# A change to a kernel

A Trainium2 kernel in raw Bass. Each change is traced through the code before it is run; then its result is given, and at the end why.

## The inputs

The reference program's inputs, by name, type and shape:

~~~text
x: float32 [2, 2048, 512]
cond_1024: float32 [2, 512]
itok_BxS_2_50255: int32 [2, 2048]
L0_cond_W: float32 [512, 1024]
L0_cond_b: float32 [512]
L0_cond_alpha: float32 [512]
L1_cond_time_maa_k: float32 [512]
L1_cond_time_maa_r: float32 [512]
L1_cond_w_recept: float32 [512, 512]
L1_cond_w_key: float32 [16, 512, 1024]
L1_cond_w_value: float32 [16, 1024, 512]
L2_cond_W_z: float32 [512, 512]
L2_cond_U_z: float32 [512, 512]
L2_cond_C_z: float32 [512, 512]
L2_cond_b_z: float32 [512]
L2_cond_W_r: float32 [512, 512]
L2_cond_U_r: float32 [512, 512]
L2_cond_C_r: float32 [512, 512]
L2_cond_b_r: float32 [512]
L2_cond_W: float32 [512, 512]
L2_cond_U: float32 [512, 512]
L2_cond_C: float32 [512, 512]
L2_cond_b: float32 [512]
L3_cond_base_layer: float32 [512, 512]
L3_cond_w1: float32 [512, 512]
L3_cond_b1: float32 [512]
L3_cond_w2: float32 [512, 8192]
L3_cond_b2: float32 [8192]
L3_cond_ln_g: float32 [512]
L3_cond_ln_b: float32 [512]
~~~

## The kernel

This version passes the check below. Parts that the changes do not touch are left out, as marked.

~~~python
# ... lines 1 to 5 stand in the diff
I32 = mybir.dt.int32
ALU = mybir.AluOpType
ACT = mybir.ActivationFunctionType
AX_X = mybir.AxisListType.X
P = 128
B = 2
T = 2048
D = 512
NG = 4
KC = D // P
S = KC * B
TC = 256
NCH = T // TC
TOKC = TC * B
U = 32
G = 16
NM = 4
CM = NCH // NM
SPAN = T // NM
NI = SPAN // U
R, Z, H, L = range(4)
E = 16
F = 1024
FC = F // P
CAP = B * T // E
PASSES = CAP // P
FH = F // 512
NTOK = B * T
NT = NTOK // P
Q = NT // B // NM
TPC = TOKC // P
TH = TC // P
RANK = 8
LN_EPS = 1e-5
NPIECE = 2 * D * RANK // D
OT = (NM - 1) * SPAN // NI
ADAPT_AT = 8
HASH = 5099 % E
def clear_semaphores(nc, sems):
    with nc.Block() as block:
        @block.vector
        def _(dve):
            for sem in sems:
                dve.sem_clear(sem)
def grouped(t):
    return t.rearrange("p (c b) -> p c b", b=B)
def turned(t, s):
    return t[:, 0:P].rearrange("p (c r) -> p c r", c=KC)[:, :, B * s:B * s + B]
def at(ring, n):
    return ring[:, :, B * n:B * n + B]
def load_leaky(sp, k, dram):
    sp.dma_start(k.wz, dram["wz"]).then_inc(k.leaky_in, 16)
    sp.dma_start(k.wh, dram["wh"]).then_inc(k.leaky_in, 16)
    sp.dma_start(k.alpha[:], dram["alpha"]).then_inc(k.leaky_in, 16)
def load_gru(sp, k, dram):
    for g in range(3):
        sp.dma_start(k.wg[:, g], dram["wg"][g]).then_inc(k.gru_in, 16)
    for g in range(3):
        sp.dma_start(k.ug[:, g], dram["ug"][g]).then_inc(k.gru_in, 16)
# ... lines 65 to 76 stand in the diff
                             start=False, stop=(q == KC - 1), tile_position=(0, 32 * j), skip_group_check=True)
    return last
def project(pe, bank, w, x, q):
    for j in range(NG):
        last = pe.matmul(bank[32 * j:32 * j + B * G, 0:P], x[:, q, :], w[:, q, j * P:(j + 1) * P],
                         start=False, stop=(q == KC - 1), tile_position=(0, 32 * j), skip_group_check=True)
    return last
def chunk_steps(a, c):
    return a[:, bass.ds(c * (TC * S) + S, TC * S)].rearrange("p (t c b) -> p t c b", c=KC, b=B)
def minus_previous(dve, dx, k, now, c):
    dve.tensor_tensor(dx[:, 0], k.before[:, bass.ds(c * S, S)].rearrange("p (c b) -> p c b", b=B), now[:, 0], ALU.subtract)
    return dve.tensor_tensor(dx[:, 1:TC], now[:, 0:TC - 1], now[:, 1:TC], ALU.subtract)
def conditioning(nc, k, dram):
    with ExitStack() as ctx:
        sb = lambda n, s, d=F32: ctx.enter_context(nc.sbuf_tensor(n, s, d))
        sems = []
        def sem(n):
            sems.append(ctx.enter_context(nc.semaphore(n)))
            return sems[-1]
        cw = sb("cond_w", [P, 3, KC, D])
        cond_rows = sb("cond_rows", [P, KC, G, B])
        w1 = sb("ada_w1", [P, KC, KC, P])
        lnb = sb("ln_gb1", [P, 3, KC])
        ones = sb("ones", [P, P])
        cen = sb("centred", [P, S])
        sq = sb("squares", [P, S])
        st = sb("stats", [P, 8])
        ae = sb("ada", [P, S])
        hp = sb("hidden_pre", [P, S])
        hid = k.hidden
        loads = sem("c_loads")
        v, pes, acts = sem("c_dve"), sem("c_pe"), sem("c_act")
        bank = k.banks
        block = ctx.enter_context(nc.Block())
        @block.sync
        def _(sp):
            sp.dma_start(k.A[:, 0:S], dram["cond"]).then_inc(loads, 16)
            sp.dma_start(lnb[:], dram["lnb"]).then_inc(loads, 16)
            sp.dma_start(k.bias[:], dram["bias"]).then_inc(loads, 16)
            sp.dma_start(w1[:], dram["w1"]).then_inc(loads, 16)
            for g in range(3):
                sp.dma_start(cw[:, g], dram["cg"][g]).then_inc(loads, 16)
            for c in range(NCH):
                sp.dma_start(k.A[:, S + c * TC * S:S + (c + 1) * TC * S],
                             dram["x"][:, c * TC * S:(c + 1) * TC * S]).then_inc(k.x_loaded, 16)
        @block.vector
        def _(dve):
# ... lines 124 to 131 left out
            step(dve.tensor_copy(st[:, 0:2], bank[0][:, 0:2]))
            step(dve.tensor_scalar(st[:, 2:4], st[:, 0:2], 1.0 / D, None, ALU.mult))
            for b in range(B):
                step(dve.tensor_scalar(grouped(cen[:])[:, :, b], grouped(k.A[:, 0:S])[:, :, b], st[:, 2 + b:3 + b], None, ALU.subtract))
            step(dve.tensor_tensor(sq[:], cen[:], cen[:], ALU.mult))
            dve.wait_ge(pes, 2)
            step(dve.tensor_scalar(st[:, 4:6], bank[1][:, 0:2], 1.0 / D, LN_EPS, ALU.mult, ALU.add))
            dve.wait_ge(acts, 1)
            step(dve.reciprocal(st[:, 6:8], st[:, 0:2]))
            for b in range(B):
                step(dve.tensor_scalar(grouped(ae[:])[:, :, b], grouped(cen[:])[:, :, b], st[:, 6 + b:7 + b], None, ALU.mult))
            for b in range(B):
                step(dve.tensor_tensor(grouped(ae[:])[:, :, b], grouped(ae[:])[:, :, b], lnb[:, 0, :], ALU.mult))
            for b in range(B):
                step(dve.tensor_tensor(grouped(ae[:])[:, :, b], grouped(ae[:])[:, :, b], lnb[:, 1, :], ALU.add))
            step(dve.tensor_copy(cond_rows[:], grouped(k.A[:, 0:S]).unsqueeze(2).to_broadcast([P, KC, G, B])))
            dve.wait_ge(pes, 3)
            for b in range(B):
                step(dve.tensor_tensor(grouped(hp[:])[:, :, b], grouped(bank[5][:, 0:S])[:, :, b], lnb[:, 2, :], ALU.add))
            for g in range(3):
                dve.wait_ge(pes, 4 + g)
                step(dve.tensor_tensor(k.bias[:, g, :], bank[2 + g][:, 0:P], k.bias[:, g, :], ALU.add))
            step(dve.memset(k.A[:, (T + 1) * S:(T + 1) * S + 2 * G * S], 0.0))
        @block.scalar
        def _(act):
            act.wait_ge(v, 7)
            act.activation(st[:, 0:2], st[:, 4:6], ACT.Sqrt).then_inc(acts, 1)
# ... lines 159 to 161 left out
        def _(pe):
# ... lines 163 to 168 left out
            cond = grouped(k.A[:, 0:S])
            over_features(bank[0][:, 0:2], lambda c: ones[:], lambda c: cond[:, c, :]).then_inc(pes, 1)
            pe.wait_ge(v, 6)
            over_features(bank[1][:, 0:2], lambda c: ones[:], lambda c: grouped(sq[:])[:, c, :]).then_inc(pes, 1)
            pe.wait_ge(v, 14)
            for o in range(KC):
                last = over_features(bank[5][:, o * B:(o + 1) * B], lambda c: w1[:, c, o, :], lambda c: grouped(ae[:])[:, c, :])
            last.then_inc(pes, 1)
            pe.wait_ge(v, 15)
            for g in range(3):
                for q in range(KC):
                    for j in range(NG):
                        last = pe.matmul(bank[2 + g][32 * j:32 * j + B * G, 0:P], cond_rows[:, q].rearrange("p s b -> p (s b)"), cw[:, g, q, j * P:(j + 1) * P],
# ... lines 182 to 184 left out
def routing(nc, k, dram):
    with ExitStack() as ctx:
        sb = lambda n, s, d=F32: ctx.enter_context(nc.sbuf_tensor(n, s, d))
# ... lines 188 to 202 left out
        keep = sb("keep", [P, NT])
# ... lines 204 to 207 left out
        pairs = sb("pairs_f", [1, 2 * NM])
# ... lines 209 to 229 left out
        def _(dve):
# ... lines 231 to 238 left out
            step(dve.tensor_scalar(ei[:], ei[:], HASH, None, ALU.mult))
# ... lines 240 to 249 left out
            while d < NT:
                step(dve.tensor_copy(run[1 - a][:, 0:d], run[a][:, 0:d]))
                step(dve.tensor_tensor(run[1 - a][:, d:NT], run[a][:, d:NT], run[a][:, 0:NT - d], ALU.add))
# ... lines 253 to 255 left out
            def place(out, before):
                step(dve.tensor_tensor(before[:], before[:], within, ALU.add))
                step(dve.tensor_tensor(before[:], before[:], hot[:], ALU.mult))
                step(dve.tensor_reduce(out[:], before[:], AX_X, ALU.add))
            step(dve.tensor_tensor(run[a][:], run[a][:], tot[:], ALU.subtract))
            place(pos, run[a])
            step(dve.tensor_scalar(keep[:], pos[:], float(CAP), None, ALU.is_le))
# ... lines 263 to 266 left out
            while d < Q:
                step(dve.tensor_copy(tiles(run[1 - a])[:, :, 0:d], tiles(run[a])[:, :, 0:d]))
                step(dve.tensor_tensor(tiles(run[1 - a])[:, :, d:Q], tiles(run[a])[:, :, d:Q], tiles(run[a])[:, :, 0:Q - d], ALU.add))
                a = 1 - a
                d *= 2
            for q in range(Q):
                step(dve.tensor_tensor(tiles(run[1 - a])[:, NM:2 * NM, q], tiles(run[a])[:, NM:2 * NM, q], tiles(run[a])[:, 0:NM, Q - 1], ALU.add))
            step(dve.tensor_copy(run[1 - a][:, 0:NT // B], run[a][:, 0:NT // B]))
            a = 1 - a
            step(dve.tensor_tensor(run[a][:], run[a][:], tot[:], ALU.subtract))
            place(rank, run[a])
            step(dve.tensor_scalar(late[:], rank[:], float(P), None, ALU.is_gt))
            step(dve.tensor_scalar(slot[:], ef[:], float(P), -1.0, ALU.mult, ALU.add))
            step(dve.tensor_tensor(slot[:], slot[:], rank[:], ALU.add))
            step(dve.tensor_scalar(dif[:], late[:], float((E - 1) * P), None, ALU.mult))
            step(dve.tensor_tensor(slot[:], slot[:], dif[:], ALU.add))
            dve.tensor_tensor(late[:], late[:], keep[:], ALU.mult).then_inc(late_made, 1)
            step(dve.tensor_tensor(dif[:], slot[:], trash[:], ALU.subtract))
            step(dve.tensor_tensor(dif[:], dif[:], keep[:], ALU.mult))
            step(dve.tensor_tensor(dif[:], dif[:], trash[:], ALU.add))
            step(dve.tensor_copy(k.put[:], dif[:]))
            step(dve.tensor_scalar(slot[:], slot[:], -float(E * CAP), None, ALU.add))
            step(dve.tensor_tensor(slot[:], slot[:], keep[:], ALU.mult))
            step(dve.tensor_scalar(slot[:], slot[:], float(E * CAP), None, ALU.add))
            step(dve.tensor_copy(k.get[:], slot[:]))
            dve.wait_ge(late_counted, 1)
            step(dve.tensor_reduce(pairs[:].rearrange("p (b m) -> p b m", b=B),
                                   k.banks[2][0:1, 0:NT].rearrange("p (b m q) -> p b m q", b=B, m=NM), AX_X, ALU.add))
            step(dve.tensor_tensor(pairs[:, 0:NM], pairs[:, 0:NM], pairs[:, NM:2 * NM], ALU.add))
            step(dve.tensor_scalar(pairs[:, 0:NM], pairs[:, 0:NM], 1.0, None, ALU.min))
            step(dve.tensor_scalar(pairs[:, 0:NM], pairs[:, 0:NM], float(E // 2), float(E // 2), ALU.mult, ALU.add))
            step(dve.tensor_copy(k.pairs[:], pairs[:, 0:NM]))
        @block.tensor
        def _(pe):
            pe.wait_ge(made, 7)
            pe.wait_ge(v, 7)
            flat = hot[:].rearrange("p n e -> p (n e)")
            pe.matmul(k.banks[0][:, :], upto[:], flat, start=True, stop=True)
            pe.matmul(k.banks[1][:, :], ones[:], flat, start=True, stop=True).then_inc(counted, 1)
            pe.wait_ge(late_made, 1)
            pe.matmul(k.banks[2][:, 0:NT], ones[:], late[:], start=True, stop=True).then_inc(late_counted, 1)
    clear_semaphores(nc, sems)
assert NPIECE == NI
assert OT * NI == (NM - 1) * SPAN
def recurrences(nc, k, dram, leaky, gru, out=None):
    with_l, with_g = leaky is not None, gru is not None
    tag = k.next_run()
    with ExitStack() as ctx:
        sb = lambda n, s, d=F32: ctx.enter_context(nc.sbuf_tensor(n + tag, s, d))
        sems = []
        def sem(n):
            sems.append(ctx.enter_context(nc.semaphore(n + tag)))
            return sems[-1]
        ready = sem("s_ready")
        gates = with_g * [R, Z, H] + with_l * [L]
        bank = [[k.banks[2 * g], k.banks[2 * g + 1]] for g in range(4)]
# ... lines 323 to 338 stand in the diff
        warm = sb("warm", [P, D], BF16)
        opened = sem("s_opened")
        adapter = with_l and not with_g
        if adapter:
            w2 = sb("ada_w2", [P, KC, D])
            b2 = sb("ada_b2", [B, D])
            xw = sb("ada_xw", [B, D])
            zeros = sb("zeros", [P, D])
            zeros_made, zero_out, w2_in, xw_ps, xw_ready, xw_out = (sem("c_" + n) for n in (
                "zeros_made", "zero_out", "w2_in", "xw_ps", "xw_ready", "xw_out"))
        outputs = with_g and not with_l
        if outputs:
            o_sb = sb("out_early", [P, OT * S])
            early_ps, early_ready, early_stored = (sem("o_" + n) for n in ("early_ps", "early_ready", "early_stored"))
        def early_steps(i):
            return k.A[:, bass.ds(S + i * (OT * S), OT * S)].rearrange("p (t c b) -> p t c b", c=KC, b=B)
        block = ctx.enter_context(nc.Block())
        if outputs:
            @block.sync
            def _(sp):
                with sp.Fori(0, NI) as n:
                    sp.wait_ge(early_ready, n * KC + KC + 1)
                    sp.dma_start(out[:, bass.ds(n * (OT * S), OT * S)], o_sb[:]).then_inc(early_stored, 16)
                sp.wait_ge(early_stored, 16 * NI + 16)
        if adapter:
            @block.sync
            def _(sp):
                def load_piece(p):
                    sp.dma_start(w2[:], dram["w2"][:, bass.ds(p, 1)].rearrange("p o k n -> p (o k) n")).then_inc(w2_in, 16)
                    sp.dma_start(b2[:], dram["b2"][:, bass.ds(p * D, D)]).then_inc(w2_in, 16)
                def clear_slots(p):
                    for name in ("expert_in", "expert_out"):
                        sp.dma_start(dram[name][bass.ds(p * (2 * P), 2 * P), :].rearrange("(q p) d -> p q d", p=P),
                                     zeros[:].unsqueeze(1).to_broadcast([P, 2, D])).then_inc(zero_out, 16)
                load_piece(0)
                sp.wait_ge(zeros_made, 1)
                sp.dma_start(dram["expert_out"][E * CAP:E * CAP + 1, :], zeros[0:1, :]).then_inc(zero_out, 16)
                with sp.Fori(0, NPIECE - 1) as p:
                    clear_slots(p)
                    sp.wait_ge(xw_ready, p + 1)
                    sp.dma_start(dram["xw"][:, bass.ds(p, 1), :].rearrange("b o n -> b (o n)"), xw[:]).then_inc(xw_out, 16)
                    load_piece(p + 1)
                clear_slots(NPIECE - 1)
                sp.wait_ge(xw_ready, NPIECE)
                sp.dma_start(dram["xw"][:, NPIECE - 1, :], xw[:]).then_inc(xw_out, 16)
                sp.wait_ge(xw_out, 16 * NPIECE + 16)
                sp.wait_ge(zero_out, 16 * (2 * NPIECE + 1))
        def weights_are_in(engine):
            if with_l:
                engine.wait_ge(k.leaky_in, 16 * 3)
            if with_g:
                engine.wait_ge(k.gru_in, 16 * 6)
        @block.tensor
        def _(pe):
            weights_are_in(pe)
            pe.wait_ge(ready, 1)
            for n in range(8):
                last = pe.matmul(k.banks[n][:, :], warm[:, 0:P], warm[:, :], start=True, stop=True)
            last.then_inc(opened, 1)
            w_in = [k.wg[:, R], k.wg[:, Z], k.wg[:, H], k.wz] if with_g else [None, None, None, k.wz]
            def inputs(g, p):
                return xp_l[:, p] if g == L else xp_g[:, p]
            for g in gates:
                if g in (R, L):
                    pe.wait_ge(xp_g_in if g == R else xp_l_in, 1)
                pe.wait_ge(const_in[g], 1)
                for q in range(KC):
                    project(pe, bank[g][0], w_in[g], inputs(g, 0), q)
            with pe.Fori(0, NI) as i:
                for u in range(U):
                    st = i * U + u
# ... lines 410 to 417 stand in the diff
                    g, q = s // KC, s % KC
                    if g in gates:
                        if s == 0:
                            pe.wait_ge(xp_g_in, i * 2 + p + 2)
                        if s == L * KC:
                            pe.wait_ge(xp_l_in, i * 2 + p + 2)
                        if q == 0:
                            pe.wait_ge(const_in[g], i * 2 + p + 2)
                        project(pe, bank[g][1 - p], w_in[g], inputs(g, 1 - p), q)
                    if with_g:
                        pe.wait_ge(rh_ready, st + 1)
                        matvec(pe, bank[H][p], k.ug[:, H], rh[:, :, 0:B * (s + 1)]).then_inc(h_ps, 1)
                    if with_l and with_g:
                        pe.wait_ge(l_h, st + 1)
                        matvec(pe, bank[L][p], k.wh, k.h_leaky[:, :, state_window(u)]).then_inc(l_ps, 1)
                    if adapter and u // KC == ADAPT_AT // KC:
                        q = u % KC
                        if q == 0:
                            pe.wait_ge(w2_in, 32 * i + 32)
                        last = pe.matmul(k.banks[0][0:B, :], grouped(k.hidden[:])[:, q, :], w2[:, q, :], start=(q == 0), stop=(q == KC - 1))
                        if q == KC - 1:
                            last.then_inc(xw_ps, 1)
                    elif outputs and u % (2 * KC) < KC:
                        o = u // (2 * KC)
                        if u % KC == 0:
                            pe.wait_ge(early_ready, i * KC + o + 1)
                        for n in range(2 * (u % KC), 2 * (u % KC) + 2):
                            b, q = n // KC, n % KC
                            last = pe.matmul(k.banks[7][:, b * OT:(b + 1) * OT], k.layer[:, b, q, o * P:(o + 1) * P],
                                             early_steps(i)[:, :, q, b], start=(n == 0), stop=(q == KC - 1), skip_group_check=True)
                        if u % KC == KC - 1:
                            last.then_inc(early_ps, 1)
                    elif not (with_l and with_g):
                        for _ in range(3):
                            pe.matmul(k.banks[2 if with_l else 6][0:B, :], warm[:, 0:B], warm[:, :], start=True, stop=True)
        @block.scalar
        def _(act):
            weights_are_in(act)
            act.wait_ge(opened, 1)
            def begin(g, p):
                act.activation(bank[g][p][:, 0:P], k.bias[:, g, :], ACT.Copy).then_inc(const_in[g], 1)
            for g in gates:
                begin(g, 0)
            if with_g:
                begin(R, 1)
            with act.Fori(0, NI) as i:
                for u in range(U):
                    st = i * U + u
                    p, s = u // G, u % G
                    if with_g:
# ... lines 468 to 498 stand in the diff
                pool.sem_inc(g_added, 2)
# ... lines 500 to 506 stand in the diff
                    begun = i * U + p * G + 1
                    if with_g:
                        wait_alone(k, pool, r_ps, begun)
                        stage(xp_g[:, p], gru, i, p + 2).then_inc(xp_g_in, 1)
                    if with_l:
# ... lines 512 to 523 stand in the diff
                dve.sem_inc(early_ready, 1)
                dve.sem_inc(early_stored, 16)
            if adapter:
                dve.memset(zeros[:], 0.0).then_inc(zeros_made, 1)
                dve.sem_inc(xw_out, 16)
            if with_l:
                dve.wait_ge(k.leaky_in, 16 * 3)
                for b in range(B):
# ... lines 532 to 538 stand in the diff
                dve.tensor_copy(k.before[:, 0:S], k.A[:, 0:S])
                dve.tensor_copy(at(k.h_leaky, U), grouped(k.A[:, 0:S]))
            dve.memset(warm[:], 0.0).then_inc(ready, 1)
            dve.wait_ge(ready, 1)
            with dve.Fori(0, NI) as i:
                for u in range(U):
                    st = i * U + u
# ... lines 546 to 552 stand in the diff
                        dve.tensor_tensor(at(rh, s), gr[:], h, ALU.mult).then_inc(rh_ready, 1)
                        dve.wait_ge(z_ps, st + 1)
# ... lines 555 to 561 stand in the diff
                            if o == 0:
                                dve.wait_ge(early_stored, 16 * i + 16)
                            dve.wait_ge(early_ps, i * KC + o + 1)
                            dve.scalar_tensor_tensor(o_sb[:].rearrange("p (t c b) -> p b t c", c=KC, b=B)[:, :, :, o],
# ... lines 566 to 589 stand in the diff
                        dve.tensor_tensor(xw[:], k.banks[0][0:B, :], b2[:], ALU.add).then_inc(xw_ready, 1)
    clear_semaphores(nc, sems + with_l * [k.leaky_in] + with_g * [k.gru_in])
def experts(nc, k, dram, m, recept):
    tag = k.next_run()
    with ExitStack() as ctx:
        sb = lambda n, s, d=F32: ctx.enter_context(nc.sbuf_tensor(n + tag, s, d))
        sems = []
        def sem(n):
            sems.append(ctx.enter_context(nc.semaphore(n + tag)))
            return sems[-1]
        maa = sb("maa", [P, 2, KC])
        key, val = k.key, k.val
        w_in = [sem(f"m_w_in{s}") for s in range(2)]
        maa_in, recept_in, shifted, mixed, rows_t, rows_ready, idx_ready, rows_free, xr_mixed, r_ps, r_ready = (sem("m_" + n) for n in (
            "maa_in", "recept_in", "shifted", "mixed", "rows_t", "rows_ready", "idx_ready", "rows_free", "xr_mixed", "r_ps", "r_ready"))
        with ExitStack() as c1:
            dx = c1.enter_context(nc.sbuf_tensor("dx" + tag, [P, TC, KC, B], F32))
            xk = c1.enter_context(nc.sbuf_tensor("xk" + tag, [P, KC, B, TC], F32))
            wr = c1.enter_context(nc.sbuf_tensor("w_recept" + tag, [P, KC, KC, P], F32))
            xr = c1.enter_context(nc.sbuf_tensor("xr" + tag, [P, KC, TOKC], F32))
            rows = c1.enter_context(nc.sbuf_tensor("rows" + tag, [P, TPC, D], F32))
            put = [c1.enter_context(nc.sbuf_tensor(f"put{n}" + tag, [P, 1], I32)) for n in range(TPC)]
            block = c1.enter_context(nc.Block())
            @block.sync
            def _(sp):
                sp.dma_start(maa[:], dram["maa"]).then_inc(maa_in, 16)
                sp.dma_start(wr[:], dram["w_recept"]).then_inc(recept_in, 16)
                for s in range(2):
                    sp.dma_start(key[s][:], dram["w_key"][s]).then_inc(w_in[s], 16)
                    sp.dma_start(val[s][:], dram["w_value"][s]).then_inc(w_in[s], 16)
            @block.vector
            def _(dve):
                dve.wait_ge(maa_in, 16)
                dve.sem_inc(mixed, 1)
                with dve.Fori(0, CM) as c:
                    now = chunk_steps(k.A, m * CM + c)
                    dve.tensor_copy(k.before[:, bass.ds((m * CM + c + 1) * S, S)], k.A[:, bass.ds((m * CM + c + 1) * (TC * S), S)]).then_inc(shifted, 1)
                    minus_previous(dve, dx, k, now, m * CM + c).then_inc(shifted, 1)
                    dve.wait_ge(shifted, 2 * c + 2)
                    dve.wait_ge(rows_t, c * TPC + TPC)
                    for o in range(KC):
                        last = dve.scalar_tensor_tensor(xk[:, o].rearrange("p b t -> p t b"), dx[:, :, o, :], maa[:, 0, o:o + 1],
                                                 now[:, :, o, :], ALU.mult, ALU.add)
                    last.then_inc(mixed, 1)
# ... lines 634 to 638 left out
                    dve.wait_ge(r_ps, c * KC + KC)
                    for o in range(KC):
                        last = dve.scalar_tensor_tensor(xr[:, o].rearrange("p (t b) -> p t b", b=B), dx[:, :, o, :], maa[:, 1, o:o + 1],
                                                        now[:, :, o, :], ALU.mult, ALU.add)
# ... lines 643 to 645 left out
            def _(pe):
                pe.sem_inc(rows_t, TPC)
                pe.sem_inc(r_ps, KC)
                pe.wait_ge(recept_in, 16)
                with pe.Fori(0, CM) as c:
# ... lines 651 to 657 left out
                    for o in range(KC):
# ... lines 659 to 661 left out
                        last.then_inc(r_ps, 1)
            @block.scalar
            def _(act):
                act.sem_inc(rows_ready, TPC)
                act.sem_inc(r_ready, KC)
                with act.Fori(0, CM) as c:
# ... lines 668 to 671 left out
                    for o in range(KC):
                        act.wait_ge(r_ps, c * KC + o + 1 + KC)
                        act.activation(recept[:, bass.ds(c, 1), o].rearrange("p c t b -> p (c t b)"), k.banks[4 + o][:, :], ACT.Sigmoid).then_inc(r_ready, 1)
            @block.gpsimd
            def _(pool):
                pool.sem_inc(rows_free, 1)
                with pool.Fori(0, CM) as c:
# ... lines 679 to 684 left out
                    pool.sem_inc(rows_free, 1)
        with ExitStack() as c2:
# ... lines 687 to 699 left out
            def pairs_of(engine):
                return engine.value_load(k.pairs[0:1, bass.ds(m, 1)], min_val=E // 2, max_val=PASSES * E // 2)
# ... lines 702 to 704 left out
            def _(sp):
                pairs = pairs_of(sp)
                for s in range(2):
                    sp.dma_start(xin[s][:], slots("expert_in", s)).then_inc(x_in[s], 16)
                with sp.Fori(0, pairs - 1) as i:
# ... lines 710 to 716 left out
            def _(pe):
                pairs = pairs_of(pe)
                with pe.Fori(0, pairs) as i:
# ... lines 720 to 745 left out
            def _(act):
                pairs = pairs_of(act)
                act.sem_inc(rel_ready, FH)
                with act.Fori(0, pairs) as i:
# ... lines 750 to 756 left out
                for s in range(2):
                    wait_alone(k, act, y_out[s], pairs * 16 + 16)
            @block.vector
            def _(dve):
                pairs = pairs_of(dve)
                dve.sem_inc(hid_ready, FH)
                dve.sem_inc(yo_ready, 1)
                for s in range(2):
                    dve.sem_inc(y_out[s], 16)
                with dve.Fori(0, pairs) as i:
                    for s in range(2):
# ... lines 768 to 770 left out
                        for h in range(FH):
                            dve.wait_ge(rel_ready, item * FH + h + 1 + FH)
                            dve.tensor_tensor(sq[h][:], rel[h][:], rel[h][:], ALU.mult).then_inc(sq_ready, 1)
# ... lines 774 to 780 left out
def combine(nc, k, dram, m, recept):
    tag = k.next_run()
    with ExitStack() as ctx:
        sb = lambda n, s, d=F32: ctx.enter_context(nc.sbuf_tensor(n + tag, s, d))
# ... lines 785 to 798 left out
        def _(dve):
# ... lines 800 to 803 left out
            for i in range(CM):
                for n in range(TPC):
# ... lines 806 to 810 left out
                    dve.tensor_tensor(ry[:, n], recept[:, i, :, h * P:(h + 1) * P, b],
                                      k.banks[i * TPC + n][:, :].rearrange("p (c t) -> p c t", c=KC), ALU.mult).then_inc(mulled, 1)
                    dve.wait_ge(mulled, done)
                    here = k.A[:, bass.ds(S + (m * CM + i) * (TC * S) + h * (P * S), P * S)].rearrange("p (t c b) -> p c t b", c=KC, b=B)[:, :, :, b]
                    dve.tensor_tensor(here, here, ry[:, n], ALU.add).then_inc(added, 1)
# ... lines 816 to 831 left out
def mixture(nc, k, dram, m):
    with nc.sbuf_tensor("recept" + k.next_run(), [P, CM, KC, TC, B], F32) as recept:
        experts(nc, k, dram, m, recept)
        combine(nc, k, dram, m, recept)
def adapted_layers(nc, k, dram):
    with ExitStack() as ctx:
# ... lines 838 to 854 left out
        def _(dve):
            dve.wait_ge(base_in, 16)
            for b in range(B):
                for c in range(KC):
                    dve.wait_ge(low_ps, b * KC + c + 1)
                    dve.tensor_tensor(k.layer[:, b, c, :], base[:, c, :], k.banks[b * KC + c][:, :], ALU.add).then_inc(added, 1)
    clear_semaphores(nc, [low_in, base_in, low_ps, added])
def adapted_output(nc, k, dram, out):
    with ExitStack() as ctx:
        sem = lambda n: ctx.enter_context(nc.semaphore(n))
        o_sb = [ctx.enter_context(nc.sbuf_tensor(f"out_sb{s}", [P, TC * S], F32)) for s in range(2)]
# ... lines 866 to 880 left out
        def _(dve):
            dve.sem_inc(out_ready, KC)
            dve.sem_inc(stored[0], 16)
            dve.sem_inc(stored[1], 16)
            with dve.Fori(0, CM // 2) as i:
                for s in range(2):
                    c = 2 * i + s
                    dve.wait_ge(stored[s], 16 * i + 16)
                    for o in range(KC):
                        dve.wait_ge(out_ps, c * KC + o + 1)
                        dve.scalar_tensor_tensor(o_sb[s][:].rearrange("p (t c b) -> p b t c", c=KC, b=B)[:, :, :, o],
                                                 chunk_steps(k.A, NCH - CM + c)[:, :, o, :].rearrange("p t b -> p b t"), 2.0,
                                                 k.banks[o][:, :].rearrange("p (b t) -> p b t", b=B), ALU.mult, ALU.add).then_inc(out_ready, 1)
        @block.sync
        def _(sp):
            with sp.Fori(0, CM // 2) as i:
                for s in range(2):
                    c = 2 * i + s
                    sp.wait_ge(out_ready, c * KC + 2 * KC)
                    sp.dma_start(out[:, bass.ds((NCH - CM + c) * (TC * S), TC * S)], o_sb[s][:]).then_inc(stored[s], 16)
            for s in range(2):
                sp.wait_ge(stored[s], 16 * (CM // 2) + 16)
class Kept:
    runs = 0
    def next_run(self):
        self.runs += 1
        return f"_run{self.runs}"
def cond_resid_program(nc, dram, out):
    dram["xw"] = nc.dram_tensor("adapter_rows", (B, NPIECE, D), F32, kind="Internal").ap()
    dram["expert_in"] = nc.dram_tensor("expert_in", (E * CAP + NTOK, D), F32, kind="Internal").ap()
    dram["expert_out"] = nc.dram_tensor("expert_out", (E * CAP + 1, D), F32, kind="Internal").ap()
    with ExitStack() as ctx:
        k = Kept()
        keep = lambda n, s, d=F32: ctx.enter_context(nc.sbuf_tensor(n, s, d))
        k.A = keep("acts", [P, (T + 1) * S + 2 * G * S])
        weights = keep("weights", [P, 2 * KC * F + 2 * FC * D])
        at = 0
        def part(pattern, **axes):
            nonlocal at
            size = 1
            for n in axes.values():
                size *= n
            at += size
            return weights[:, at - size:at].rearrange(pattern, **axes)
        k.wh = part("p (k n) -> p k n", k=KC, n=D)
        k.wz = part("p (k n) -> p k n", k=KC, n=D)
        k.ug = part("p (g k n) -> p g k n", g=3, k=KC, n=D)
        k.wg = part("p (g k n) -> p g k n", g=3, k=KC, n=D)
        at = 0
        k.key = [part("p (k n) -> p k n", k=KC, n=F) for _ in range(2)]
        k.val = [part("p (k n) -> p k n", k=FC, n=D) for _ in range(2)]
        k.alpha = keep("leaky_alpha", [P, KC])
        k.leaky_in = ctx.enter_context(nc.semaphore("leaky_in"))
        k.gru_in = ctx.enter_context(nc.semaphore("gru_in"))
        k.hidden = keep("hidden", [P, S])
# ... lines 936 to 942 stand in the diff
        k.pairs = keep("pairs", [1, NM], I32)
        k.banks = [ctx.enter_context(nc.psum_tensor(f"bank{n}", [P, 512], F32)) for n in range(8)]
        k.passed = ctx.enter_context(nc.semaphore("passed"))
        k.scattered = ctx.enter_context(nc.semaphore("scattered"))
        k.gathered = [[ctx.enter_context(nc.semaphore(f"gathered{i}_{n}")) for n in range(TPC)] for i in range(CM)]
        k.x_loaded = ctx.enter_context(nc.semaphore("x_loaded"))
        conditioning(nc, k, dram)
        routing(nc, k, dram)
        recurrences(nc, k, dram, 0, None)
        mixture(nc, k, dram, 0)
        with nc.Fori(1, NM) as m:
            recurrences(nc, k, dram, m, m - 1)
            mixture(nc, k, dram, m)
        k.layer = keep("layer", [P, B, KC, D])
        adapted_layers(nc, k, dram)
        recurrences(nc, k, dram, None, NM - 1, out)
        adapted_output(nc, k, dram, out)
def kernel(**inputs):
    import numpy as np
    import concourse.bacc as bacc
    from concourse.bass_utils import run_bass_kernel_spmd
    def features_first(a, *axes):
        a = np.ascontiguousarray(a)
        for ax in sorted((x % a.ndim for x in axes), reverse=True):
            s = a.shape
            a = a.reshape(s[:ax] + (4, 4, 32) + s[ax + 1:])
            a = np.moveaxis(a, ax + 1, ax)
            a = a.reshape(s[:ax] + (4, 128) + s[ax + 1:])
        return a
    def moving(w):
        return np.ascontiguousarray(features_first(w, 0).transpose(1, 0, 2))
    def stationary(w):
        return np.ascontiguousarray(features_first(w, 0, 1).transpose(1, 0, 2, 3))
    def vector(v):
        return features_first(v, 0).T
    def rows(v):
        return np.repeat(v.reshape(NG, P), P // NG, axis=0)
    a = {n: np.asarray(v) for n, v in inputs.items()}
    w0 = a["L0_cond_W"]
    x = features_first(a["x"], 2).transpose(3, 1, 2, 0)
    wk = features_first(a["L1_cond_w_key"], 1).transpose(0, 2, 1, 3)
    wv = features_first(a["L1_cond_w_value"], 2).reshape(E, FC, P, KC * P).transpose(0, 2, 1, 3)
    w2 = features_first(a["L3_cond_w2"], 0).reshape(KC, P, 2, KC, KC, 32, RANK)
    w2 = w2.transpose(1, 2, 6, 0, 4, 3, 5).reshape(P, NPIECE, KC, D)
    b2 = a["L3_cond_b2"].reshape(2, 4, 4, 32, RANK).transpose(0, 4, 2, 1, 3).reshape(1, NPIECE * D)
    arrays = {
        "x": x.reshape(P, T * S),
        "cond": features_first(a["cond_1024"], 1).transpose(2, 1, 0).reshape(P, S),
# ... lines 991 to 998 left out
        "ug": np.stack([moving(a["L2_cond_" + n]) for n in ("U_r", "U_z", "U")]),
# ... lines 1000 to 1010 left out
    dram = {n[3:]: nc.dram_tensor(n, v.shape, mybir.dt.from_np(v.dtype), kind="ExternalInput").ap() for n, v in arrays.items()}
    out = nc.dram_tensor("out", (P, T * S), F32, kind="ExternalOutput").ap()
    cond_resid_program(nc, dram, out)
    got = run_bass_kernel_spmd(nc, [arrays], core_ids=[0]).results[0]["out"]
    return np.ascontiguousarray(np.asarray(got).reshape(4, 32, T, KC, B).transpose(4, 2, 0, 3, 1).reshape(B, T, D))
~~~

## The check

Each version is built for the chip and then run in the instruction-level simulator with its race detector on. The run must end, and the outputs must be finite and agree with the reference within bounds. A version can fail by a data race, a semaphore race, a deadlock, NaN or inf, wrong values, a read of memory that it has not written, or a refusal by the build. The simulator fills memory that was never written with NaN and refuses most reads of bytes that still belong to an earlier tile.

## Change 1, to the kernel above

~~~diff
--- before.py
+++ after.py
@@ -1,5 +1,6 @@
 import concourse.bass as bass
 from concourse import mybir
+import math
 from contextlib import ExitStack
 F32 = mybir.dt.float32
 BF16 = mybir.dt.bfloat16
@@ -65,12 +66,19 @@
 def wait_alone(k, engine, sem, value):
     engine.wait_ge(sem, value)
     engine.sem_inc(k.passed, 1)
+def second(t):
+    return t.rearrange("p (c b e) -> p c b e", c=KC, e=2)[:, :, :, 1]
+def first(t):
+    return t.rearrange("p (c b e) -> p c b e", c=KC, e=2)[:, :, :, 0]
 def state_window(u):
     s = u % G
     first = U if u == 0 else u - s
     return slice(B * first, B * (first + s + 1))
+def gru_states(ring, u):
+    c = state_window(u)
+    return ring.rearrange("p (n c b e) -> p c n b e", c=KC, b=B, e=2)[:, :, c.start // B:c.stop // B, :, 1]
 def matvec(pe, bank, w, states):
-    m = states.shape[2]
+    m = math.prod(states.shape[2:])
     for q in range(KC):
         for j in range(NG):
             last = pe.matmul(bank[32 * j:32 * j + m, 0:P], states[:, q, :], w[:, q, j * P:(j + 1) * P],
@@ -323,16 +331,17 @@
         const_in = [sem(f"const_in{g}") if g in gates else None for g in range(4)]
         if with_l:
             leak = sb("leak", [P, KC, B])
-            x_ring = sb("l_x_ring", [P, 2, G, KC, B])
+            x_ring = sb("l_x_ring", [P, 2, G, 2 * S])
             xp_l = sb("l_x_proj", [P, 2, KC, G * B])
             tl = sb("l_t", [P, P])
-            gl, gx, hl, up = (sb(n, [P, KC, B]) for n in ("l_gate", "l_gate_x", "l_h_leak", "l_update"))
+            add_l, up = (sb(n, [P, 2 * S]) for n in ("l_gate_and_h", "l_update"))
             xp_l_in, x_ring_in, l_ps, l_pre, l_gate, l_chain, l_h, l_added = (sem("l_" + n) for n in (
                 "xp_in", "x_ring_in", "ps", "pre", "gate", "chain", "h", "added"))
         if with_g:
             xp_g = sb("g_x_proj", [P, 2, KC, G * B])
             tz, tr, th = (sb(n, [P, P]) for n in ("z_t", "r_t", "h_t"))
-            gz, gr, gh, zh, keep = (sb(n, [P, KC, B]) for n in ("gate_z", "gate_r", "cand", "z_cand", "keep_h"))
+            gr = sb("gate_r", [P, KC, B])
+            times_g, add_g = (sb(n, [P, 2 * S]) for n in ("zero_and_z", "cand_and_keep"))
             rh = sb("rh", [P, KC, G * B])
             xp_g_in, r_ps, z_ps, h_ps, pre_r, pre_z, pre_h, r_gate, z_gate, cand, rh_ready, g_chain, g_h, g_added = (sem("g_" + n) for n in (
                 "xp_in", "r_ps", "z_ps", "h_ps", "pre_r", "pre_z", "pre_h", "r_gate", "z_gate", "cand", "rh_ready", "chain", "h", "added"))
@@ -410,8 +419,8 @@
                     p, s = u // G, u % G
                     if with_g:
                         pe.wait_ge(g_h, st + 1)
-                        matvec(pe, bank[R][p], k.ug[:, R], k.h_gru[:, :, state_window(u)]).then_inc(r_ps, 1)
-                        matvec(pe, bank[Z][p], k.ug[:, Z], k.h_gru[:, :, state_window(u)]).then_inc(z_ps, 1)
+                        matvec(pe, bank[R][p], k.ug[:, R], gru_states(k.h_gru, u)).then_inc(r_ps, 1)
+                        matvec(pe, bank[Z][p], k.ug[:, Z], gru_states(k.h_gru, u)).then_inc(z_ps, 1)
                     elif with_l:
                         pe.wait_ge(l_h, st + 1)
                         matvec(pe, bank[L][p], k.wh, k.h_leaky[:, :, state_window(u)]).then_inc(l_ps, 1)
@@ -468,31 +477,38 @@
                         act.wait_ge(pre_r, st + 1)
                         act.activation(gr[:], turned(tr, s), ACT.Sigmoid).then_inc(r_gate, 1)
                         act.wait_ge(pre_z, st + 1)
-                        act.activation(gz[:], turned(tz, s), ACT.Sigmoid).then_inc(z_gate, 1)
+                        act.activation(second(times_g[:]), turned(tz, s), ACT.Sigmoid).then_inc(z_gate, 1)
                     if s % KC == KC - 1:
                         g = (s + 1) // KC % 4
                         if g in gates:
                             begin(g, p if s == G - 1 else 1 - p)
                     if with_g:
                         act.wait_ge(pre_h, st + 1)
-                        act.activation(gh[:], turned(th, s), ACT.Tanh).then_inc(cand, 1)
+                        act.activation(first(add_g[:]), turned(th, s), ACT.Tanh).then_inc(cand, 1)
                     if with_l:
                         act.wait_ge(l_pre, st + 1)
-                        act.activation(gl[:], turned(tl, s), ACT.Sigmoid).then_inc(l_gate, 1)
-                        act.wait_ge(l_chain, 3 * st + 3)
+                        act.activation(first(add_l[:]), turned(tl, s), ACT.Sigmoid).then_inc(l_gate, 1)
+                        act.wait_ge(l_chain, 2 * st + 2)
                         if s == 0:
                             act.wait_ge(l_added, i * 2 + p + 1)
-                        act.activation(at(k.h_leaky, u + 1), up[:], ACT.Tanh).then_inc(l_h, 1)
+                        act.activation(at(k.h_leaky, u + 1), second(up[:]), ACT.Tanh).then_inc(l_h, 1)
         @block.gpsimd
         def _(pool):
             def block_of(span, i, n):
                 return k.A[:, bass.ds(S + span * (SPAN * S) + i * (U * S) + n * (G * S), G * S)].rearrange("p (t c b) -> p t c b", c=KC, b=B)
             def stage(x, span, i, n):
                 return pool.tensor_copy(x.rearrange("p c (t b) -> p t c b", b=B), block_of(span, i, n))
-            def add(span, i, p, ring):
-                here = block_of(span, i, p)
-                states = ring[:, :, B * (G * p + 1):B * (G * p + G + 1)].rearrange("p c (t b) -> p t c b", b=B)
+            def keep_inputs(i, n):
+                pairs = x_ring[:, n % 2].rearrange("p t (c b e) -> p t c b e", c=KC, e=2)
+                return pool.tensor_copy(pairs[:, :, :, :, 1], block_of(leaky, i, n))
+            def add_leaky(i, p):
+                here = block_of(leaky, i, p)
+                states = k.h_leaky[:, :, B * (G * p + 1):B * (G * p + G + 1)].rearrange("p c (t b) -> p t c b", b=B)
                 return pool.tensor_tensor(here, here, states, ALU.add)
+            def add_gru(i, p):
+                here = block_of(gru, i, p)
+                states = k.h_gru[:, (G * p + 1) * 2 * S:(G * p + G + 1) * 2 * S].rearrange("p (t c b e) -> p t c b e", c=KC, b=B, e=2)
+                return pool.tensor_tensor(here, here, states[:, :, :, :, 1], ALU.add)
             if with_g:
                 for n in range(2):
                     stage(xp_g[:, n], gru, 0, n).then_inc(xp_g_in, 1)
@@ -500,7 +516,9 @@
             if with_l:
                 for n in range(2):
                     stage(xp_l[:, n], leaky, 0, n).then_inc(xp_l_in, 1)
-                pool.tensor_copy(x_ring[:, 0], block_of(leaky, 0, 0)).then_inc(x_ring_in, 1)
+                pool.memset(x_ring[:], 0.0).then_inc(x_ring_in, 1)
+                pool.wait_ge(x_ring_in, 1)
+                keep_inputs(0, 0).then_inc(x_ring_in, 1)
                 pool.sem_inc(l_added, 2)
             with pool.Fori(0, NI) as i:
                 for p in range(2):
@@ -512,12 +530,12 @@
                         wait_alone(k, pool, l_ps, begun)
                         stage(xp_l[:, p], leaky, i, p + 2).then_inc(xp_l_in, 1)
                         wait_alone(k, pool, l_h, begun)
-                        pool.tensor_copy(x_ring[:, 1 - p], block_of(leaky, i, p + 1)).then_inc(x_ring_in, 1)
+                        keep_inputs(i, p + 1).then_inc(x_ring_in, 1)
                         wait_alone(k, pool, l_h, begun + G)
-                        add(leaky, i, p, k.h_leaky).then_inc(l_added, 1)
+                        add_leaky(i, p).then_inc(l_added, 1)
                     if with_g:
                         wait_alone(k, pool, g_h, begun + G)
-                        add(gru, i, p, k.h_gru).then_inc(g_added, 1)
+                        add_gru(i, p).then_inc(g_added, 1)
         @block.vector
         def _(dve):
             if outputs:
@@ -532,7 +550,7 @@
                     dve.tensor_scalar(leak[:, :, b], k.alpha[:], -1.0, 1.0, ALU.mult, ALU.add)
                 dve.sem_inc(l_h, 1)
             if with_g:
-                dve.sem_inc(g_h, 1)
+                dve.memset(times_g[:], 0.0).then_inc(g_h, 1)
             if adapter:
                 dve.memset(k.h_gru[:], 0.0)
                 dve.memset(at(k.h_leaky, 0), 0.0)
@@ -546,7 +564,7 @@
                     p, s = u // G, u % G
                     before = u if u else U
                     if with_g:
-                        h = at(k.h_gru, before)
+                        h = second(k.h_gru[:, before * 2 * S:(before + 1) * 2 * S])
                         dve.wait_ge(r_ps, st + 1)
                         dve.transpose(tr[:], bank[R][p][:, 0:P]).then_inc(pre_r, 1)
                         dve.wait_ge(r_gate, st + 1)
@@ -555,7 +573,7 @@
                         dve.transpose(tz[:], bank[Z][p][:, 0:P]).then_inc(pre_z, 1)
                     if with_l:
                         dve.wait_ge(l_h, st + 1)
-                        dve.tensor_tensor(hl[:], at(k.h_leaky, before), leak[:], ALU.mult).then_inc(l_chain, 1)
+                        dve.tensor_tensor(second(add_l[:]), at(k.h_leaky, before), leak[:], ALU.mult).then_inc(l_chain, 1)
                     if with_g:
                         if outputs and u % (2 * KC) == KC + 1:
                             o = u // (2 * KC)
@@ -566,24 +584,22 @@
                                                      early_steps(i)[:, :, o, :].rearrange("p t b -> p b t"), 2.0,
                                                      k.banks[7][:, 0:B * OT].rearrange("p (b t) -> p b t", b=B), ALU.mult, ALU.add).then_inc(early_ready, 1)
                         dve.wait_ge(z_gate, st + 1)
-                        dve.scalar_tensor_tensor(keep[:], gz[:], -1.0, h, ALU.add, ALU.mult).then_inc(g_chain, 1)
+                        dve.scalar_tensor_tensor(second(add_g[:]), second(times_g[:]), 1.0, h, ALU.subtract, ALU.mult, reverse0=True).then_inc(g_chain, 1)
                         dve.wait_ge(h_ps, st + 1)
                         dve.transpose(th[:], bank[H][p][:, 0:P]).then_inc(pre_h, 1)
                         dve.wait_ge(cand, st + 1)
-                        dve.tensor_tensor(zh[:], gz[:], gh[:], ALU.mult).then_inc(g_chain, 1)
-                        dve.wait_ge(g_chain, 2 * st + 2)
+                        dve.wait_ge(g_chain, st + 1)
                         if s == 0:
                             dve.wait_ge(g_added, i * 2 + p + 1)
-                        dve.tensor_tensor(at(k.h_gru, u + 1), zh[:], keep[:], ALU.subtract).then_inc(g_h, 1)
+                        dve.tensor_tensor_scan(k.h_gru[:, (u + 1) * 2 * S:(u + 2) * 2 * S], times_g[:], add_g[:], 0.0, ALU.mult, ALU.add).then_inc(g_h, 1)
                     if with_l:
                         dve.wait_ge(l_ps, st + 1)
                         dve.transpose(tl[:], bank[L][p][:, 0:P]).then_inc(l_pre, 1)
                         if s == 0:
-                            dve.wait_ge(x_ring_in, i * 2 + p + 1)
+                            dve.wait_ge(x_ring_in, i * 2 + p + 2)
                         dve.wait_ge(l_gate, st + 1)
-                        dve.tensor_tensor(gx[:], gl[:], x_ring[:, p, s], ALU.mult).then_inc(l_chain, 1)
-                        dve.wait_ge(l_chain, 3 * st + 2)
-                        dve.tensor_tensor(up[:], gx[:], hl[:], ALU.add).then_inc(l_chain, 1)
+                        dve.wait_ge(l_chain, 2 * st + 1)
+                        dve.tensor_tensor_scan(up[:], x_ring[:, p, s], add_l[:], 0.0, ALU.mult, ALU.add).then_inc(l_chain, 1)
                     if adapter and u == ADAPT_AT + KC:
                         dve.wait_ge(xw_out, 16 * i + 16)
                         dve.wait_ge(xw_ps, i + 1)
@@ -936,7 +952,7 @@
         k.bias = keep("gate_const", [P, 4, P])
         k.ident = keep("ident", [P, P])
         k.h_leaky = keep("h_leaky", [P, KC, (U + 1) * B])
-        k.h_gru = keep("h_gru", [P, KC, (U + 1) * B])
+        k.h_gru = keep("h_gru", [P, (U + 1) * 2 * S])
         k.before = keep("before", [P, (NCH + 1) * S])
         k.put = keep("put", [P, NT], I32)
         k.get = keep("get", [P, NT], I32)
~~~

### Trace

**Step 1. Inventory.**
- `import math`; new helpers `second`, `first`, `gru_states`; `matvec` takes `m = math.prod(states.shape[2:])`.
- SBUF: `x_ring` becomes [P, 2, G, 16]. `gl/gx/hl` give way to `add_l` [P, 16], and `up` becomes [P, 16]. `gz/gh/zh/keep` give way to `times_g` and `add_g` [P, 16].
- PE: R and Z read `gru_states(k.h_gru, u)`.
- ACT: sigmoid and tanh write into the interleaved tiles, and the `l_chain` wait is now `2 * st + 2`.
- Pool: `keep_inputs`, `add_leaky`, `add_gru`; `x_ring` is zeroed first, with one more `x_ring_in` increment.
- DVE: `memset(times_g)` carries the first `g_h` increment. Two scans replace three elementwise instructions; the `g_chain` wait is `st + 1`, `l_chain` `2 * st + 1`, `x_ring_in` `i * 2 + p + 2`.
- `k.h_gru` becomes [P, 33 * 16].

**Step 2. GRU arithmetic.** Does the scan give the old state? Per element the scan forms state = times * state + add. At an even element times is 0 and add is the candidate, so state = c. At the next odd element times is z and add is what `second(add_g[:])` got: `second(times_g[:]), 1.0, h, ALU.subtract, ALU.mult, reverse0=True`, that is (1 - z) * h. The result is z*c + (1 - z)*h. The old code formed z*c - (z - 1)*h, which is equal. The carry into the next pair meets a zero and is dropped, provided it is finite.

**Step 3. Leaky arithmetic.** Even: x_ring 0, add = gate, so state = gate. Odd: x * gate + leak * h. The old `up` was gl * x + hl. ACT applies Tanh to `second(up[:])`, the odd elements. Agreement again.

**Step 4. Layouts.** S = 8, so 16 elements split as c=4, b=2, e=2, with steps 4, 2, 1. `second` yields [P, 4, 2], the shape of `turned(...)`, `leak` and `at(k.h_leaky, ...)`. `keep_inputs` views [P, 16, 16] as t, c, b, e and drops e, giving [P, 16, 4, 2] as `block_of` does. `add_gru` for p=0 takes columns 16 to 272, slots 1 to 16; for p=1, columns 272 to 528, slots 17 to 32. The last column is 528 = 33 * 16, inside the tile.

**Step 5. PE operand.** `state_window(0)` is slice(64, 66), so `gru_states` takes n = 32 to 33: shape [P, 4, 1, 2], m = 2. At u=1 the slice is 0 to 4, n = 0 to 2, m = 4. At u=15, n = 0 to 16, m = 32. At u=31, n = 16 to 32, m = 32. `states[:, q, :]` is [P, n, 2] with steps 16 and 2, and its columns run in step-then-batch order, as in `rh`. Output rows 32j to 32j+m stay in one column strip. Partitions come from dim 0 only, and later dims stay inside the row, as the Trainium skill's SBUF page requires. For `rh` and `k.h_leaky`, shape[2:] has one entry, so m is unchanged. The Trainium skill does not say that a stationary operand with two free dims is refused, and it mentions a 3-D weight pattern for DoubleRow; how the builder compares shapes is not printed.

**Step 6. First reads of h_gru.** Who writes slot 32 and slot 0 before GRU step 0? The adapter run executes `dve.memset(k.h_gru[:], 0.0)` over all 528 columns, in a Block that ends before the first GRU run. Slot 0 is never written again and is read at u=1 to 15 as zero. Slots 1 to 15 come from the scans. No NaN can enter through the window.

**Step 7. Zeros of times_g.** Could the memset land on top of a sigmoid result? It increments `g_h` on completion. PE waits `g_h >= 1` for step 0, then `z_ps`, then the DVE transpose and `pre_z`, then ACT writes the odd elements. The scan waits `z_gate` beyond that. The memset therefore precedes both, and the count still starts at 1. At st=1 PE wants 2, which the first scan supplies; at st=1023 it wants 1024, which 1023 scans supply.

**Step 8. GRU hazards.** The scan reads add_g odd (`g_chain >= st + 1`, one increment per step), add_g even (`cand >= st + 1`) and times_g (`z_gate`). For overwriting, ACT's next write to times_g needs `pre_z` of st+1, whose transpose needs `z_ps`, whose matmuls need `g_h` from this scan's completion. The next cand write is later still. The next DVE write to add_g follows a wait on `z_gate` for st+1, also beyond this scan. Both inputs start at partition 0, so the VectorE quadrant hang does not arise. The two engines writing one tile touch different 4-byte words.

**Step 9. Slot reuse in h_gru.** At i=1, s=0, p=0 the scan waits `g_added >= 3`: 2 from the start plus the add of window 0 of i=0. That add read slots 1 to 16. At p=1 the wait is 4. PE's old reads were finished before their `r_ps` and `z_ps`, on which DVE waited. Closed by `dve.wait_ge(g_added, i * 2 + p + 1)`.

**Step 10. x_ring.** The counts: memset 1, `keep_inputs(0, 0)` 2, then one per half. DVE at i=0, p=0 waits 2; p=1 waits 3, which `keep_inputs(0, 1)` gives; i=1, p=0 waits 4, given by `keep_inputs(0, 2)` into slot 0; i=31, p=1 waits 65, given at i=31, p=0. Between memset and copy stands `pool.wait_ge(x_ring_in, 1)`, the wait that GpSimd needs. Refilling slot 1-p waits `l_h >= begun`, meaning every step of the preceding half, hence its scan, is done. The copy leaves even elements zero.

**Step 11. Leaky chain.** Two increments per step: product 2st+1, scan 2st+2. The scan waits the first and `l_gate`; ACT waits the second. The next product into add_l waits `l_h >= st + 2`, which follows this scan and ACT's read of `up`; ACT's next gate write follows `l_pre` of st+1, later again. No wait counts the removed third increment.

**Step 12. Remaining places.** No printed line still uses gl, gx, hl, gz, gh or zh; routing's `keep` is its own. The local `first` in `state_window` hides the helper only there. `k.h_gru` grows by 1056 bytes and `x_ring` by 1 KiB per partition; the second expert stage's tiles are left out, so no total can be formed. The scan operands are fp32 in SBUF. The scan adds two roundings per result, much as before.

**Step 13. Weighing.** No fault was found. The riskiest new access is the scan's whole-tile read of `times_g`, whose zeros are closed by `dve.memset(times_g[:], 0.0).then_inc(g_h, 1)` and whose gates by `dve.wait_ge(z_gate, st + 1)`. What remains open is whether the builder accepts the two-dim stationary view and `reverse0`. The forecast is a pass.

Verdict before the run: it passes the check (chance of passing: 80 in 100).

### Result

The version was refused by the build.

~~~text
AssertionError: matmul: the stationary operand (lhsT) lowers to [[528, 128], [16, 2], [2, 2]], which must be a [K, M] pattern with exactly one free dimension (got 3 dims including the partition dim); slice or rearrange lhsT so its free dims merge (the compiler back end: "RHS AP can only have one free dimension")
  line 970, in cond_resid_program: recurrences(nc, k, dram, m, m - 1)
  line 400, in recurrences: @block.tensor
  line 422, in _: matvec(pe, bank[R][p], k.ug[:, R], gru_states(k.h_gru, u)).then_inc(r_ps, 1)
  line 84, in matvec: last = pe.matmul(bank[32 * j:32 * j + m, 0:P], states[:, q, :], w[:, q, j * P:(j + 1) * P],
~~~

## Trying a fix

The message rejects the stationary view `gru_states(k.h_gru, u)` in the R matvec. Its row is 528 elements; `[16, 2]` is two slots and `[2, 2]` is the batches, so this is u = 1, q = 0. The new slot order c, b, e puts batches 2 elements apart, but slots 16 apart. Two batches span only 4, so the two dims cannot merge; at u = 0 the single slot leaves one dim. The Z matvec reads the same view. A repair must make the slot step twice the batch step while each scan still writes 16 contiguous elements. The order b, c, e gives batch step 8 and slot step 16. Changing the layout covers every window and adds no copy. The scan inputs, the ring of x and `add_gru` must use that order too.

~~~diff
--- before.py
+++ after.py
@@ -68,7 +68,7 @@
     engine.sem_inc(k.passed, 1)
 def second(t):
-    return t.rearrange("p (c b e) -> p c b e", c=KC, e=2)[:, :, :, 1]
+    return t.rearrange("p (b c e) -> p c b e", c=KC, e=2)[:, :, :, 1]
 def first(t):
-    return t.rearrange("p (c b e) -> p c b e", c=KC, e=2)[:, :, :, 0]
+    return t.rearrange("p (b c e) -> p c b e", c=KC, e=2)[:, :, :, 0]
 def state_window(u):
     s = u % G
@@ -76,6 +76,5 @@
     return slice(B * first, B * (first + s + 1))
 def gru_states(ring, u):
-    c = state_window(u)
-    return ring.rearrange("p (n c b e) -> p c n b e", c=KC, b=B, e=2)[:, :, c.start // B:c.stop // B, :, 1]
+    return ring.rearrange("p (n c e) -> p c n e", c=KC, e=2)[:, :, state_window(u), 1]
 def matvec(pe, bank, w, states):
     m = math.prod(states.shape[2:])
@@ -500,5 +499,5 @@
                 return pool.tensor_copy(x.rearrange("p c (t b) -> p t c b", b=B), block_of(span, i, n))
             def keep_inputs(i, n):
-                pairs = x_ring[:, n % 2].rearrange("p t (c b e) -> p t c b e", c=KC, e=2)
+                pairs = x_ring[:, n % 2].rearrange("p t (b c e) -> p t c b e", c=KC, e=2)
                 return pool.tensor_copy(pairs[:, :, :, :, 1], block_of(leaky, i, n))
             def add_leaky(i, p):
@@ -508,5 +507,5 @@
             def add_gru(i, p):
                 here = block_of(gru, i, p)
-                states = k.h_gru[:, (G * p + 1) * 2 * S:(G * p + G + 1) * 2 * S].rearrange("p (t c b e) -> p t c b e", c=KC, b=B, e=2)
+                states = k.h_gru[:, (G * p + 1) * 2 * S:(G * p + G + 1) * 2 * S].rearrange("p (t b c e) -> p t c b e", c=KC, b=B, e=2)
                 return pool.tensor_tensor(here, here, states[:, :, :, :, 1], ALU.add)
             if with_g:
~~~

For fixed q, slot and batch form one column index with step 8, so R and Z get one free dim of at most 32 columns. All scan operands share the order b, c, e, and each pair stays adjacent. Sizes and semaphore counts do not change. The x copy and GRU add use three free dims, as existing Pool accesses do. The main remaining risk is that the build stopped before it reached `reverse0` and the GRU scan. A pass is likely. Chance of passing: 81 in 100.

The patched version passed the check.

The run confirms that the build accepts the slot order b, c, e and that all checked values agree, although it was not run on a chip. The patch cures the fault for the check and keeps both scans and their waits. The try's "must" goes too far: for the two dims to merge, the slot step has only to be twice the batch step, and a copy of the states into a buffer laid out as before would also give the operand one free dim. `math.prod` still works but is no longer needed. No hunk was tested alone.

## Why change 1 failed

The rule comes from the message: in this fp32 matmul lhsT must lower to a pattern with exactly one free dimension, so two dims of more than one element each pass only where the outer step equals the inner count times the inner step. Before the change, `k.h_gru` was [P, KC, (U + 1) * B]. Step and batch shared its last dim, so every window was one contiguous run for each `q`.

On a chip. The build refuses this version, so no program exists and nothing reaches a chip.

The trace in hindsight. Step 5 met the very operand, `gru_states(k.h_gru, u)`, and even gave its "steps 16 and 2". It then leaned on the 3-D DoubleRow pattern, an fp8 mode that says nothing of this fp32 matmul. Step 13 left the view open and still forecast a pass.

The printed code gave a sign: `conditioning` flattens its stationary operand with `cond_rows[:, q].rearrange("p s b -> p (s b)")`, and `rh` and `k.h_leaky` keep step and batch in one dim. Asking whether the two steps merge would have set this operand apart from all of those. The patched version settles the other open point: `reverse0` is accepted.

Steps 7 and 10 used a wrong loop count. SPAN is 512 and NI is 16, so the last trip is i = 15 and the last st is 511, not 31 and 1023. The waits still balance: the last `x_ring_in` wait, 33, is met by the copy at i = 15, p = 0, and the TensorE block's last `g_h` wait, 512, by 1 + 511. Step 1 also miscounted: the two scans replace four elementwise instructions, those that wrote `zh`, the new `k.h_gru` state, `gx` and `up`, not three.

To carry over. When a change interleaves a buffer that feeds a matmul as its stationary operand, write the lowered strides for a window longer than one step and check that the free dims merge into one.
